# A change to a kernel

A Trainium2 kernel in raw Bass. Each change is traced through the code before it is run; then its result is given, and at the end why.

## The inputs

From the reference program:

~~~python
kernel_name = 'mk_gnn_preln_d4_gnn_r32_34ef06'
~~~

The reference program's inputs, by name, type and shape:

~~~text
x: float32 [3125, 256]
src: int32 [53125]
dst: int32 [53125]
edge_attr_4: float32 [53125, 4]
edge_attr_64: float32 [53125, 64]
L0_gnn_gamma: float32 [256]
L0_gnn_beta: float32 [256]
L0_gnn_W1: float32 [256, 256]
L0_gnn_a_src1: float32 [4, 64]
L0_gnn_a_dst1: float32 [4, 64]
L0_gnn_b1: float32 [256]
L0_gnn_W2: float32 [256, 256]
L0_gnn_a_src2: float32 [8, 32]
L0_gnn_a_dst2: float32 [8, 32]
L0_gnn_b2: float32 [256]
L0_gnn_Wu: float32 [512, 256]
L0_gnn_bu: float32 [256]
L1_gnn_mlp_w: float32 [5, 512, 256]
L1_gnn_mlp_b: float32 [5, 256]
L1_gnn_ew1: float32 [5, 1, 128]
L1_gnn_ew2: float32 [5, 3, 128]
L1_gnn_bn_g: float32 [5, 256]
L1_gnn_bn_b: float32 [5, 256]
L2_gnn_W: float32 [256, 256]
L2_gnn_b: float32 [256]
L3_gnn_W1: float32 [256, 576]
L3_gnn_b1: float32 [256]
L3_gnn_W2: float32 [256, 256]
L3_gnn_b2: float32 [256]
L3_gnn_W_ih: float32 [768, 256]
L3_gnn_b_ih: float32 [768]
L3_gnn_W_hh: float32 [768, 256]
L3_gnn_b_hh: float32 [768]
~~~

## The kernel

This version passes the check below. Parts that the changes do not touch are left out, as marked.

~~~python
from contextlib import ExitStack
import numpy as np
import concourse.bass as bass
from concourse import mybir
F32 = mybir.dt.float32
F16 = mybir.dt.float16
BF16 = mybir.dt.bfloat16
I32 = mybir.dt.int32
U32 = mybir.dt.uint32
ALU = mybir.AluOpType
ACT = mybir.ActivationFunctionType
AX = mybir.AxisListType
ET = mybir.EngineType
P = 128
N = 3125
NT = -(-N // P)
NP = NT * P
D = 256
E = 53125
CH = -(-E // P)
EP = CH * P
U = 4
GR = 128
NB = 4
S = GR * NB
GROUPS = S // U
CHX = CH + U
SL = 440
assert SL >= CH + NT - 1 and S >= CH + NT - 1 + NT * (U - 1) - (U - 1) and GROUPS % 4 == 0
# ... lines 30 to 36 stand in the diff
CT = GROUPS * CS
ROUNDS = GROUPS // 4
AT = 256
HALVES = 512
CARRY, AT_BITS = 512, 3
WIDE = 4 * CS * WD
# ... lines 43 to 49 stand in the diff
HW = 16
HD = 512
HEAD = HD // HW + 1
SUMS = HW * HEAD
ROW = SUMS + 4
HALF = ROW // 2
PLAN_CHUNKS = 34
ED = 64
PADSRC, PADDST = NP - 1, 4095
# ... lines 59 to 70 left out
PIECES = (0, 1) + tuple(range(PT, NT + 1, PT))
LAG = 3
LO = 2048.0
FEAT, FEAT_LO = NP - 64, NP - 32
# ... lines 75 to 79 left out
class Order:
    def __init__(self, engine, semaphore):
        self.engine, self.semaphore, self.base, self.n = engine, semaphore, 0, 0
    def did(self, instruction):
        instruction.then_inc(self.semaphore, 1)
        self.n += 1
        return self.n
    def need(self, n):
        self.engine.wait_ge(self.semaphore, self.base + n)
    def link(self, instruction):
        self.need(self.did(instruction))
    def skip(self, n):
        self.engine.nop().then_inc(self.semaphore, n)
        self.n += n
        return self.n
    def begin(self, per, first=0):
        self.start, self.per = self.base + self.n - first * per, per
    def enter(self, i):
        self.base, self.n = self.start + i * self.per, 0
    def leave(self, rounds):
        assert self.n == self.per, (self.n, self.per)
        self.base, self.n = self.start + rounds * self.per, 0
# ... lines 102 to 107 left out
def read_registers(nc, table, at, count, engine, top):
    _, values = nc.values_load_multi_w_load_instructions(
        table[0:1, bass.ds(at, count)], engines=[engine], min_val=0, max_val=top,
        skip_runtime_bounds_check_because="the table is clamped to this range when it is made")
    return values
def program(nc, a, out):
    top = ExitStack()
    with top:
# ... lines 116 to 127 left out
        def is_first(j):
            return isinstance(j, int) and j == 0
# ... lines 130 to 143 left out
        group_table = sb("group_table", [1, GROUPS], I32)
# ... lines 145 to 151 left out
        dinv_dram, dinv_out = dram("dinv_dram", [NP], F32), sem("dinv_out", True)
# ... lines 153 to 159 left out
        waits_passed = sem("waits_passed", True)
# ... lines 161 to 183 left out
        attr4_step = sb("attr4_step", [P, S, 4], F32, early)
# ... lines 185 to 190 left out
        count_dram = dram("count_dram", [NP, PITCH], F16)
# ... lines 192 to 196 left out
        with ExitStack() as ctx:
# ... lines 198 to 200 left out
            with nc.Block() as block:
                @block.sync
                def _(sp):
                    for rows, name, there in ((dst_raw, "dst", dst_in), (src_raw, "src", raw_in)):
                        sp.dma_start(rows[:], a[name][0:EP].rearrange("(b p e) -> p b e", b=KB, p=KP)).then_inc(there, 16)
                    sp.dma_start(next_raw[:].unsqueeze(2), a["dst"][P:P + EP].rearrange("(b p e) -> p b e", b=KB, p=KP)[:, :, 0:1]).then_inc(heads_in, 16)
# ... lines 207 to 226 left out
        def norm_vector(dve, name, source):
            order, var_ready, root_ready, scales_ready = (sem(name + x) for x in ("_order", "_var_ready", "_root_ready", "_scales_ready"))
# ... lines 229 to 269 left out
        def apply_tiles(source, target, ready):
            for t in range(NT):
                nc.scalar.activation(target[:, t, :], source[:, t, :], ACT.Relu, bias=shift[:, t:t + 1], scale=rstd[:, t:t + 1]).then_inc(ready, 1)
        with_acc = top.enter_context(ExitStack())
        acc = sb("acc", [P, NT, ROW], F32, with_acc)
# ... lines 275 to 281 left out
        with ExitStack() as ctx:
# ... lines 283 to 321 left out
            heads = acc[:, 16, 0:CH]
# ... lines 323 to 364 left out
            with nc.Block() as block:
                @block.gpsimd
                def _(pool):
# ... lines 368 to 370 left out
                    nc.gpsimd.iota(step_no_i, pattern=[[1, CT]], base=0, channel_multiplier=0).then_inc(iotas_made, 1)
                    nc.gpsimd.iota(iota_key_i[:], pattern=[[1, NT], [NT, WD]], base=0, channel_multiplier=0).then_inc(iotas_made, 1)
# ... lines 373 to 377 left out
                    for b in range(NB):
                        for rows, name in ((srcrow[:, b, :], "src"), (dstrow[:, b, :], "dst"),
                                           (attrrow[:, b].rearrange("p e c -> p (e c)"), "attr4")):
                            table = a[name].rearrange("(c e) -> c e", c=CHX) if name != "attr4" else \
# ... lines 382 to 470 left out
                def _(dve):
# ... lines 472 to 569 left out
                    flat = [KP, KB, P]
# ... lines 571 to 621 left out
                    flat = [GR, NB, P]
# ... lines 623 to 643 left out
                def _(act):
# ... lines 645 to 656 left out
                    for n in range(6):
                        at = slice(n % 2 * (CT // 2), (n % 2 + 1) * (CT // 2))
                        act.wait_ge(turned_ready, n + 1)
                        nc.scalar.copy((key_step, lo_step, window)[n // 2][:, at], turned[n % 4][0:(P, P, 1)[n // 2], 0:CT // 2]).then_inc(key_taken, 1)
        with ExitStack() as ctx:
# ... lines 662 to 768 left out
            with nc.Block() as block:
                @block.scalar
                def _(act):
                    for t in range(NT):
                        if t >= 2:
                            act.wait_ge(zT_ps, t - 1)
                        nc.scalar.activation(zs[:, t % 2, :], h0[:, t, :], ACT.Identity, bias=shift[:, t:t + 1],
                                             scale=rstd[:, t:t + 1]).then_inc(z_ready, 1)
# ... lines 777 to 797 left out
                def _(dve):
# ... lines 799 to 802 left out
                    for t in range(NT):
# ... lines 804 to 806 left out
                        own = acc[:, t, 0:SUMS].rearrange("p (h c) -> p h c", h=HW)
# ... lines 808 to 814 left out
                def _(sp):
                    sp.dma_start(dinv_dram.rearrange("(t p) -> p t", p=P), dinv[:]).then_inc(dinv_out, 16)
                    for t in range(NT):
                        sp.wait_ge(score_out, t + 1)
                        sp.dma_start(att_dram[t * P:(t + 1) * P, :], acc[:, t, :]).then_inc(rows_out, 16)
# ... lines 820 to 822 left out
        def rounds(engine, work):
            for k in range(4):
                work(k, k, 0)
            with engine.Fori(1, GROUPS // 4 - 1) as i:
                for k in range(4):
                    work(i * 4 + k, k, i)
            for k in range(4):
                work(GROUPS - 4 + k, k, GROUPS // 4 - 1)
        def within(j, ahead):
            return not isinstance(j, int) or j + ahead < GROUPS
        with ExitStack() as ctx:
# ... lines 834 to 836 left out
            with ExitStack() as inner:
                idx = [sb(f"idx{r}", [P, U], I32, inner) for r in range(4)]
                rows = [sb(f"rows{r}", [P, U, ROW], F32, inner) for r in range(4)]
# ... lines 840 to 851 left out
                taken = x_sb[:].bitcast(F16)
# ... lines 853 to 855 left out
                best = sb("best", [P, HW], F32, inner)
                fall = [sb(f"fall{q}", [P, HW], F32, inner) for q in range(2)]
                scale = [sb(f"scale{q}", [P, HW], F32, inner) for q in range(2)]
                p_out = ps("p_out", [P, 2, 512], F32, inner)
                counts = ps("counts", [P, CS * AT], F32, inner)
# ... lines 861 to 863 left out
                p_node = ps("p_node", [P, 512], F32, inner)
                p_top = p_node[:, 0:U * (HW + 1)].rearrange("p (u h) -> p u h", u=U)
                p_tab = p_node[:, P:P + 2 * U * HW].rearrange("p (u h) -> p u h", u=U)
# ... lines 867 to 877 stand in the diff
                    return rows[r][:, :, 0:SUMS].rearrange("p u (h c) -> p u h c", h=HW)[:, :, :, HEAD - 1]
                with nc.Block() as block:
                    @block.sync
                    def _(sp):
                        def work(g, k, i):
                            q = k % 2
                            if not (isinstance(g, int) and g < 2):
                                sp.wait_ge(run_ready, g - 1)
                                sp.wait_ge(hotT_ready, g - 1)
                                sp.nop().then_inc(waits_passed, 1)
                            for u in range(U):
                                sp.dma_start(pen[q][u * HW:(u + 1) * HW, :],
                                             pen_dram[bass.ds(g * (U * P) + u * P, P)].partition_broadcast(HW)).then_inc(rep_in[q], 16)
# ... lines 891 to 915 stand in the diff
                        def indices(g, r):
                            nc.scalar.copy(idx[r][:], src_step[:, bass.ds(g * U, U)]).then_inc(idx_ready, 1)
                        def take_scores(g, r, i):
                            act.wait_ge(rows_in[r], i * 64 + 64)
                            if not (isinstance(g, int) and g == 0):
                                act.wait_ge(turned_in, g)
# ... lines 922 to 928 stand in the diff
                                m = nc.scalar.activation(away[:, u, :], iota_row[:], ACT.Abs, bias=column(dl_step, g * U + u), scale=-1.0)
                            m.then_inc(away_ready, 1)
                            act.wait_ge(away_ready, g + 1)
                            nc.scalar.activation(hot[r][:], away[:], ACT.Relu, bias=1.0, scale=-1.0).then_inc(hot_ready, 1)
                        def node_hot(g, q, n):
                            act.wait_ge(rep_in[q], n * 80 + 80)
                            if not is_first(g):
                                act.wait_ge(tab_ready, g)
                            nc.scalar.activation(apart[:], dl_rep[q][:], ACT.Abs, bias=pidx[:, 0:1], scale=-1.0).then_inc(apart_ready, 1)
                            act.wait_ge(apart_ready, g + 1)
# ... lines 939 to 944 stand in the diff
                        def evacuate(b, n, r):
                            act.wait_ge(counted, n)
# ... lines 947 to 953 stand in the diff
                                           ).then_inc(evacuated, 1)
                        def work(j, k, i):
                            act.wait_ge(arg_ready, j + 1)
                            nc.scalar.activation(slots(k), zz[:], ACT.Exp).then_inc(weight_ready, 1)
                            if within(j, 2):
                                take_scores(j + 2, *after(k, i, 2))
                            if within(j, 1):
                                r, n = after(k, i, 1)
                                node_hot(j + 1, r % 2, n * 2 + r // 2)
                            if within(j, 2):
                                edge_hot(j + 2, (k + 2) % 4)
                            if within(j, 4):
                                indices(j + 4, k)
                            if within(j, 1):
                                rescale(j + 1, (k + 1) % 2)
                            evacuate(j, j + 1, i if k == 0 else None)
                            if isinstance(j, int) and j == 3:
                                act.wait_ge(blank_ready, 2)
                                act.dma_start(rec_dram[0:SL * P, :].rearrange("(p n r) c -> p n (r c)", p=P, r=BLANK),
                                              blank[:].rearrange("p r c -> p (r c)").unsqueeze(1).broadcast_to([P, SL // BLANK, BLANK * REC])
                                              ).then_inc(blank_out, 16)
# ... lines 975 to 982 left out
                        rounds(act, work)
                    @block.gpsimd
                    def _(pool):
                        def gather(r, u):
# ... lines 987 to 1000 stand in the diff
                            for u in range(U):
# ... lines 1002 to 1008 stand in the diff
                        def turn(g):
                            pe.wait_ge(scores_ready, g + 1)
                            if not is_first(g):
                                pe.wait_ge(rhs_ready, g)
                            pe.nop().then_inc(waits_passed, 1)
                            nc.tensor.transpose(p_in, scores[:], ident[:]).then_inc(turned_in, 1)
                        def turn_back(g):
                            pe.wait_ge(run_ready, g + 1)
                            if not is_first(g):
# ... lines 1018 to 1020 left out
                        def node_tops(g, r):
                            pe.wait_ge(rhs_ready, g + 1)
                            pe.wait_ge(hot_ready, g + 1)
                            if not is_first(g):
                                pe.wait_ge(arg_ready, g)
# ... lines 1026 to 1028 left out
                        def look_up(g, tile):
                            pe.wait_ge(hotT_ready, g + 1)
                            pe.wait_ge(hi_ready, g + 1)
                            if not is_first(g):
                                pe.wait_ge(arg_ready, g)
# ... lines 1034 to 1036 left out
                            m.then_inc(tab_ready, 1)
                        def add_up(j, k, u):
                            pe.wait_ge(msg_ready, j * U + u + 1)
                            if u == 0 and not is_first(j):
                                pe.wait_ge(added, j)
# ... lines 1042 to 1049 stand in the diff
                            if not is_first(j):
                                pe.wait_ge(evacuated, j)
                            for v in range(CS * AT // HALVES):
                                nc.tensor.matmul(counts[:, v * HALVES:(v + 1) * HALVES], ident16[:], nothing[:], start=True, stop=False,
                                                 skip_group_check=True)
                        def carry(at):
                            nc.tensor.matmul(counts[:, 0:WC].rearrange("p (k d) -> p k d", d=WD), ident16[:], taken[:, :, bass.ds(at, WD)],
# ... lines 1057 to 1060 left out
                        def work(j, k, tiles):
# ... lines 1062 to 1064 left out
                            (word,) = read_registers(nc, step_word, j, 1, ET.PE, 2 ** 24 - 1)
# ... lines 1066 to 1071 left out
                            pe.wait_ge(hots_ready, j + 1)
                            for v in range(CS):
                                m = count(q, v, at_word(word, v))
                            m.then_inc(counted, 1)
# ... lines 1076 to 1088 left out
                        def body(i, last):
                            tiles = read_registers(nc, group_table, i * 4 + 1, 3 if last else 4, ET.PE, NT - 1)
                            for k in range(4):
                                work(i * 4 + k, k, tiles)
                        pe.wait_ge(empty_ready, 1)
# ... lines 1094 to 1096 left out
                        look_up(0, read_registers(nc, group_table, 0, 1, ET.PE, NT - 1)[0])
                        turn(1)
                        body(0, False)
                        with pe.Fori(1, GROUPS // 4 - 1) as i:
                            body(i, False)
                        body(GROUPS // 4 - 1, True)
                    @block.vector
                    def _(dve):
# ... lines 1105 to 1107 left out
                        own_slots = acc[:, :, 0:SUMS].rearrange("p t (h c) -> p t h c", h=HW)[:, :, :, HEAD - 1]
                        o.link(TT(hi, own_slots, lo, ALU.add))
                        o.did(nc.vector.memset(own_slots, 1.0))
                        o.did(nc.vector.memset(acc[:, :, SUMS:], 0.0))
# ... lines 1112 to 1119 stand in the diff
                            nc.vector.tensor_tensor_scan(run[:], pen[q][:], p_in, -BIG, ALU.add, ALU.max).then_inc(run_ready, 1)
                        def run_ends(g):
                            grp = bass.ds(g * U, U)
                            dve.wait_ge(run_turned, g + 1)
                            TS(rhs[:, :, HW], last_step[:, grp], PRESENT, None, ALU.mult)
                            TT(rhs[:, :, 0:HW], p_run, last_step[:, grp].unsqueeze(2).broadcast_to([P, U, HW]), ALU.mult).then_inc(rhs_ready, 1)
# ... lines 1126 to 1128 left out
                        def node_max():
                            return TT(found[:], p_top[:, :, 0:HW], absent[:].unsqueeze(2).broadcast_to([P, U, HW]), ALU.add)
                        def group_max():
                            return nc.vector.tensor_reduce(best[:], found[:].rearrange("p u h -> p h u"), AX.X, ALU.max)
                        def with_own(tile):
                            return TT(best[:], best[:], flat(tab[:, bass.ds(tile, 1), 0:HW]), ALU.add)
# ... lines 1135 to 1138 left out
                        def falls(g, q, tile):
                            TT(fall[q][:], flat(tab[:, bass.ds(tile, 1), HW:]), best[:], ALU.subtract).then_inc(fall_ready, 1)
                        def new_top(g, tile):
                            dve.wait_ge(fall_ready, g + 1)
                            TT(flat(tab[:, bass.ds(tile, 1), HW:]), best[:], best[:], ALU.max).then_inc(hi_ready, 1)
                        def count_hots(g, q, first, last):
                            for v in range(first, last):
                                TS(lo_hot[q][:, v, :], iota_bf[:], column(lo_step, g * CS + v), None, ALU.is_equal)
                                one = TS(key_hot[q][:, v, :], iota_key[:], column(key_step, g * CS + v), None, ALU.is_equal)
                            if last == CS:
                                one.then_inc(hots_ready, 1)
                        def edge_places(k, i):
                            if k == 0:
                                return TS(own_tile[:], src_tile[:], column(iota_row, i), None, ALU.is_equal)
                            if k == 1:
                                return nc.vector.tensor_tensor_scan(run_place[:], own_tile[:], own_tile[:], column(offset, i), ALU.add, ALU.max)
                            if k == 2:
                                return TT(run_place[:], run_place[:], own_tile[:], ALU.mult)
                            return TT(place_sum[:], place_sum[:], run_place[:], ALU.add)
                        def weigh(j, k, u):
# ... lines 1159 to 1192 stand in the diff
                            weigh(j, k, 0)
                            if not ahead:
                                for u in range(1, U):
# ... lines 1196 to 1207 stand in the diff
                            o.need(n)
                            n = o.did(with_own(tile_after))
# ... lines 1210 to 1228 stand in the diff
                        o.link(no_edge(0))
                        o.link(node_max())
                        o.link(group_max())
# ... lines 1232 to 1235 left out
                        new_top(0, tile)
                        count_hots(0, 0, 0, CS)
                        run_up(1, 1, 0)
# ... lines 1239 to 1256 stand in the diff
            with ExitStack() as inner:
                den = sb("den", [P, NT, HW], F32, inner)
                val = sb("val", [P, 5, HD], F32, inner)
# ... lines 1260 to 1277 left out
                with nc.Block() as block:
# ... lines 1279 to 1354 left out
                    def _(pe):
# ... lines 1356 to 1382 left out
                        for part, n in ((p_val[0], 4), (p_val[1], 2)):
                            first = 0 if n == 4 else 2 * D
# ... lines 1385 to 1391 left out
        with ExitStack() as ctx:
# ... lines 1393 to 1457 left out
            (turned, rest_ready, high_ready, low_ready, sums, low_out, agg_ready, news, new_ready, chunk_used, scales_ready,
             var_ready, root_ready, bn_order, scaled, w_loaded, new_taken, top_loaded) = (sem("l_" + x) for x in (
# ... lines 1460 to 1466 left out
            def load_chunk(sp, l, i, q):
                sp.wait_ge(chunk_used, l * NC + i * 2 + q + 1)
                sp.nop().then_inc(waits_passed, 1)
# ... lines 1470 to 1503 left out
            with nc.Block() as block:
# ... lines 1505 to 1541 left out
                def _(pe):
                    pe.nop().then_inc(chunk_used, 2)
                    with pe.Fori(0, LAYERS) as l:
                        pe.wait_ge(w_loaded, l * 16)
                        for t in range(NT + LAG):
                            if t < NT:
                                if t in PIECES:
                                    pe.wait_ge(scaled, l * (len(PIECES) - 1) + PIECES.index(t) + 1)
# ... lines 1550 to 1572 left out
                def _(act):
                    act.nop().then_inc(new_ready, 2)
                    def take_new(l, c):
                        act.wait_ge(news, l * (2 * NC) + c * 2 + 2)
                        for m in range(2):
                            act.wait_ge(new_taken, l * (2 * NC) + c * 2 + m + 3)
                            act.nop().then_inc(waits_passed, 1)
                            nc.scalar.activation(hT[:, m, bass.ds(c * W, W)], node_sum[m][:], ACT.Relu,
                                                 bias=bn_tab[:, bass.ds(l, 1), 0, m]).then_inc(new_ready, 1)
                    def norm_piece(piece):
                        own = slice(PIECES[piece] * P, min(PIECES[piece + 1] * P, FEAT))
                        for m in range(2):
                            r = nc.scalar.activation(hT[:, m, own], hT[:, m, own], ACT.Relu, bias=bn_rs[:, 2, m:m + 1],
                                                     scale=bn_rs[:, 1, m:m + 1])
# ... lines 1587 to 1675 left out
        with ExitStack() as ctx:
# ... lines 1677 to 1682 left out
            rows = [sb(f"g_rows{q}", [P, NP], F16, ctx) for q in range(2)]
# ... lines 1684 to 1763 left out
            with nc.Block() as block:
# ... lines 1765 to 1785 left out
                def _(pe):
                    def work(t, q, i):
                        pe.wait_ge(rowsT_in[q], i * 16 + 16)
                        pe.wait_ge(x_added, t + 1)
                        for k in range(NT):
                            m = nc.tensor.matmul(p_conv[q % 2][:].rearrange("p n d -> p (n d)"), rowsT[q][:, k, :],
                                                 hw_parts[:, k].rearrange("p n d -> p (n d)"), start=(k == 0), stop=(k == NT - 1))
                        m.then_inc(conv_ready, 1)
# ... lines 1794 to 1796 left out
                def _(act):
# ... lines 1798 to 1806 left out
                    def work(t, q, i):
                        count_row(t + 1, (q + 1) % 2, i * 2 + (q + 1) // 2)
                        low_sums(t, q, i)
# ... lines 1810 to 1813 left out
                def _(dve):
                    dve.nop().then_inc(x_added, 2)
                    o = Order(dve, g_order)
                    def finish(t, q):
# ... lines 1818 to 1824 left out
                        own = x_sb[:, bass.ds(t, 1), :].rearrange("p o d -> p (o d)")
                        nc.vector.scalar_tensor_tensor(own, sum_sb[q][:], inv_deg[q][:, 0:1], own, ALU.mult, ALU.add).then_inc(x_added, 1)
                    def work(t, q, i):
                        o.enter(t)
                        finish(t, q % 2)
# ... lines 1830 to 1834 left out
        with ExitStack() as ctx:
# ... lines 1836 to 1842 left out
            with ExitStack() as inner:
                row_parts = sb("row_parts", [P, NT, 3, D], BF16, inner)
                attr_w = sb("attr_w", [P, D], F32, inner)
                with ExitStack() as inmost:
# ... lines 1847 to 1852 left out
                    applied, turned, taken, products, row_ready, col_ready, col_out, w_zero, high_ready, rest_ready, mid_ready = (
                        sem("m_" + x) for x in ("applied", "turned", "taken", "products", "row_ready", "col_ready", "col_out", "w_zero",
                                                "high_ready", "rest_ready", "mid_ready"))
                    with nc.Block() as block:
# ... lines 1857 to 1907 left out
                        def _(dve):
# ... lines 1909 to 1913 left out
                            for t in range(NT + 2):
# ... lines 1915 to 1919 left out
                                if 1 <= t <= NT:
                                    dve.wait_ge(high_ready, t)
                                    own = row_f[:, (t - 1) % 4, :]
# ... lines 1923 to 1953 left out
                with nc.Block() as block:
# ... lines 1955 to 1973 left out
                    def _(pool):
                        def gather(g, q):
                            pool.wait_ge(idx_ready, g + 3)
                            pool.wait_ge(pre_added, g + 1)
                            pool.nop().then_inc(waits_passed, 1)
                            for u in range(4):
                                nc.gpsimd.indirect_dma_start(
                                    col_rows[q][:, u, :], None, col_dram,
                                    bass.IndirectOffsetOnAxis(ap=idx[q][:, u:u + 1].bitcast(U32), axis=0)).then_inc(rows_in[q], 16)
# ... lines 1983 to 1987 left out
                    def _(pe):
# ... lines 1989 to 1999 left out
                        def products(g, q, i, tiles):
                            pe.wait_ge(turned_sb, g + 1)
                            pe.wait_ge(pre_added, g + 1)
                            for v in range(2):
                                for half in range(2):
                                    own = slice(half * ED, (half + 1) * ED)
# ... lines 2006 to 2116 left out
                        def work(g, q, i, tiles, slot, n):
                            choose(g + 2, q, i + 1, slot, n)
                            sum_parts(g + 1, 1 - q, i + q)
                            add_sums(g, q, tiles)
# ... lines 2121 to 2150 left out
            stored = sem("stored")
# ... lines 2152 to 2169 left out
                    def store(t, q, i):
                        pool.wait_ge(rows_ready, t + 1)
                        pool.nop().then_inc(waits_passed, 1)
                        pool.dma_start(out[bass.ds(t * P, P), :], x_sb[:, bass.ds(t, 1), :].rearrange("p o d -> p (o d)")).then_inc(stored, 16)
# ... lines 2174 to 2187 left out
                    def work(t, q, i):
                        if not (isinstance(t, int) and t == NT - 1):
                            pe.wait_ge(copies, t + 1)
                            turn(t + 1, 1 - q)
                        pe.wait_ge(slot_ready, t + 1)
                        pe.wait_ge(rz_ready, t)
                        pe.wait_ge(tanh_in, t)
                        for k in range(2):
                            nc.tensor.matmul(p_rz[q][:], hslot[q][:, k, :], wh[:, k, 0:2 * D], start=(k == 0), stop=False)
                        for k in range(2):
                            nc.tensor.matmul(p_n[q][:, D:], hslot[q][:, k, :], wh[:, k, 2 * D:], start=(k == 0), stop=(k == 1))
                        pe.wait_ge(copies, t + 2)
                        for k in range(2):
                            nc.tensor.matmul(p_rz[q][:], aggT[q][:, k, :], wi[:, k, 0:2 * D], start=False, stop=(k == 1))
                        for k in range(2):
                            r = nc.tensor.matmul(p_n[q][:, 0:D], aggT[q][:, k, :], wi[:, k, 2 * D:], start=(k == 0), stop=(k == 1))
                        r.then_inc(gates_ps, 1)
# ... lines 2205 to 2214 left out
                    def work(t, q, i):
                        left = NT - t if isinstance(t, int) else NT
                        if left > 1:
                            take_sums(t + 1, 1 - q)
                        act.wait_ge(rz_ready, t + 2)
                        nc.scalar.activation(gates[q][:], gates[q][:], ACT.Sigmoid).then_inc(rz_done, 1)
                        if left > 2:
                            take_state(t + 2, q)
                        act.wait_ge(tanh_in, t + 2)
                        nc.scalar.activation(cand[q][:, 0:D], cand[q][:, 0:D], ACT.Tanh).then_inc(tanh_done, 1)
# ... lines 2225 to 2236 left out
                    def work(t, q, i):
                        o.enter(t)
                        left = NT - t if isinstance(t, int) else NT
                        if left > 2:
                            dve.wait_ge(turns, t + 1)
                            copy_sums(t + 2, q)
                        o.did(STT(gates[q][:], b2[:, 0:2 * D], column(degsrc, t), bh[:, 0:2 * D], ALU.mult, ALU.add))
                        o.did(STT(cand[q][:, 0:D], b2[:, 2 * D:], column(degsrc, t), bi[:, 2 * D:], ALU.mult, ALU.add))
                        dve.wait_ge(gates_ps, t + 2)
                        o.need(o.n)
                        TT(gates[q][:], p_rz[q][:], gates[q][:], ALU.add).then_inc(rz_ready, 1)
                        TT(cand[q][:, 0:D], p_n[q][:, 0:D], cand[q][:, 0:D], ALU.add)
                        o.link(TT(cand[q][:, D:], p_n[q][:, D:], bh[:, 2 * D:], ALU.add))
                        dve.wait_ge(rz_done, t + 1)
                        o.link(TT(cand[q][:, D:], cand[q][:, D:], gates[q][:, 0:D], ALU.mult))
                        TT(cand[q][:, 0:D], cand[q][:, 0:D], cand[q][:, D:], ALU.add).then_inc(tanh_in, 1)
                        dve.wait_ge(tanh_done, t + 1)
                        own = x_sb[:, bass.ds(t, 1), :].rearrange("p o d -> p (o d)")
                        o.did(TT(own, own, cand[q][:, 0:D], ALU.add))
                        o.link(TT(cand[q][:, D:], h3[:, bass.ds(t, 1), :].rearrange("p o d -> p (o d)"), cand[q][:, 0:D], ALU.subtract))
                        o.link(TT(cand[q][:, D:], cand[q][:, D:], gates[q][:, D:], ALU.mult))
                        TT(own, own, cand[q][:, D:], ALU.add).then_inc(rows_ready, 1)
# ... lines 2259 to 2278 left out
    def padded(array, rows, fill=0):
# ... lines 2280 to 2299 left out
~~~

## The check

Each version is built for the chip and then run in the instruction-level simulator with its race detector on. The run must end, and the outputs must be finite and agree with the reference within bounds. A version can fail by a data race, a semaphore race, a deadlock, NaN or inf, wrong values, a read of memory that it has not written, or a refusal by the build. The simulator fills memory that was never written with NaN and refuses most reads of bytes that still belong to an earlier tile. The race detector takes semaphore waits and drains, with what follows from them, as order. Queue order serves between TensorE's matmuls and transposes, except in the row-tile case below; on another engine it does not order a compute instruction's write after an earlier compute instruction's read, whatever the distance. It also counts as data races, when nothing orders them, two engines on one PSUM bank and 32-partition quadrant, reads included; two matmuls from different row tiles of one tiling mode into one bank and quadrant; and two Pool instructions in which different Q7 cores both read or both write the same 16 partitions, the cores being counted from each operand's start partition. A wait on an engine's compute instruction covers its earlier compute instructions. Most reads of SBUF or PSUM bytes last written under another tensor's name are refused, padding included.

## Change 1, to the kernel above

~~~diff
--- before.py
+++ after.py
@@ -30,7 +30,8 @@
 KB = 4
 KP = CH // KB
 PRESENT = 2.0 ** 100
-PER = 11
+PER = 10
+PIECE = (0, 7, 13, 19, 25)
 WD = 10
 WC = WD * NT
 CS = 6
@@ -43,7 +44,7 @@
 PITCH = 3584
 TENTH, TENTH_BITS = 3277, 15
 assert KP * KB == CH and WC <= AT and WIDE + WD <= AT and CT % 2 == 0 and CT // 2 <= 512
-assert CT >= CH + -(-NP // WD) and (CT - CH + 1) * WD <= PITCH and 4096 * TENTH < 2 ** 24
+assert CT >= CH + -(-NP // WD) and (CT - CH - 4 * CS + 1) * WD + AT <= PITCH and PIECE[-1] == NT and 4096 * TENTH < 2 ** 24
 HJ = 425
 HP = E // HJ
 HB = 17
@@ -867,11 +868,11 @@
                 rows_in = [sem(f"a_rows_in{r}") for r in range(4)]
                 rep_in = [sem(f"a_rep_in{q}") for q in range(2)]
                 (idx_ready, scores_ready, turned_in, run_ready, run_turned, rhs_ready, hot_ready, away_ready, tops, fall_ready, hi_ready,
-                 scale_ready, hotT_ready, tab_ready, arg_ready, weight_ready, msg_ready, sums_ready, added,
+                 scale_ready, hotT_ready, tab_ready, arg_ready, weight_ready, msg_ready, summed, scaled, added,
                  hots_ready, counted, evacuated, empty_ready, x_out, stored, apart_ready, g_order) = (sem("a_" + x) for x in (
                      "idx_ready", "scores_ready", "turned_in", "run_ready", "run_turned", "rhs_ready", "hot_ready", "away_ready", "tops",
                      "fall_ready", "hi_ready", "scale_ready", "hotT_ready", "tab_ready", "arg_ready", "weight_ready", "msg_ready",
-                     "sums_ready", "added", "hots_ready", "counted", "evacuated", "empty_ready", "x_out", "stored", "apart_ready", "order"))
+                     "summed", "scaled", "added", "hots_ready", "counted", "evacuated", "empty_ready", "x_out", "stored", "apart_ready", "order"))
                 def heads(ap):
                     return ap.rearrange("p (h c) -> p h c", h=HW)
                 def slots(r):
@@ -891,25 +892,33 @@
                             sp.dma_start(dl_rep[q][:], dl_dram[bass.ds(g * U, U), :].partition_broadcast(P)).then_inc(rep_in[q], 16)
                             if isinstance(g, int) and g == 1:
                                 sp.dma_start(x_dram, x_sb[:]).then_inc(x_out, 16)
-                            if k == 3 and not is_first(i):
-                                store(i - 1, i)
-                        def store(r, i):
-                            sp.wait_ge(evacuated, i * 4)
+                            if not (isinstance(i, int) and i < 2):
+                                store(i - 2, PIECE[k], PIECE[k + 1], i * 64 + (k * 16 - 112))
+                        def store(r, first, last, before):
+                            sp.wait_ge(evacuated, r * 4 + 4)
                             sp.nop().then_inc(waits_passed, 1)
-                            sp.wait_ge(stored, i * 16)
+                            sp.wait_ge(stored, before)
                             sp.nop().then_inc(waits_passed, 1)
                             table = store_table[:].rearrange("o r v -> o (r v)")
-                            (to,) = read_registers(nc, table, r * 2, 1, ET.SP, PITCH - WIDE)
+                            (to,) = read_registers(nc, table, r * 2, 1, ET.SP, PITCH - AT)
                             (side,) = read_registers(nc, table, r * 2 + 1, 1, ET.SP, AT)
-                            sp.dma_start(count_dram.rearrange("(k p) n -> p k n", p=P)[:, :, bass.ds(to, WIDE)],
-                                         taken[:, :, bass.ds(side, WIDE)]).then_inc(stored, 16)
+                            sp.dma_start(count_dram.rearrange("(k p) n -> p k n", p=P)[:, first:last, bass.ds(to, AT)],
+                                         taken[:, first:last, bass.ds(side, AT)]).then_inc(stored, 16)
                         sp.nop().then_inc(stored, 16)
-                        rounds(sp, work)
+                        for i in range(2):
+                            for k in range(4):
+                                work(i * 4 + k, k, i)
+                        with sp.Fori(2, ROUNDS - 1) as i:
+                            for k in range(4):
+                                work(i * 4 + k, k, i)
+                        for k in range(4):
+                            work(GROUPS - 4 + k, k, ROUNDS - 1)
                         sp.dma_start(wu[:], a["Wu"].rearrange("(k p) d -> p k d", k=4)).then_inc(c_in, 16)
                         for name, w in (("b1", slice(0, 256)), ("b2", slice(256, HD)), ("bu", slice(HD, HD + D))):
                             sp.dma_start(brow[:, w], a[name].partition_broadcast(P)).then_inc(c_in, 16)
-                        store(ROUNDS - 1, ROUNDS)
-                        sp.wait_ge(stored, ROUNDS * 16 + 16)
+                        for r in range(ROUNDS - 2, ROUNDS):
+                            store(r, 0, NT, (ROUNDS - 2) * 64 + (r - ROUNDS + 2) * 16 + 16)
+                        sp.wait_ge(stored, (ROUNDS - 2) * 64 + 48)
                         sp.dma_start(x_sb[:], x_dram).then_inc(x_back, 16)
                     @block.scalar
                     def _(act):
@@ -922,7 +931,7 @@
                             nc.scalar.copy(scores[:].rearrange("p (u h) -> p u h", u=U), slots(r)).then_inc(scores_ready, 1)
                         def edge_hot(g, r):
                             if not (isinstance(g, int) and g < 4):
-                                act.wait_ge(sums_ready, g - 3)
+                                act.wait_ge(summed, (g - 3) * U)
                             if not (isinstance(g, int) and g == 0):
                                 act.wait_ge(hot_ready, g)
                             for u in range(U):
@@ -939,6 +948,8 @@
                             nc.scalar.activation(hotT[:], apart[:], ACT.Relu, bias=1.0, scale=-1.0).then_inc(hotT_ready, 1)
                         def rescale(g, q):
                             act.wait_ge(fall_ready, g + 1)
+                            if not (isinstance(g, int) and g < 2):
+                                act.wait_ge(scaled, g - 1)
                             nc.scalar.activation(scale[q][:], fall[q][:], ACT.Exp).then_inc(scale_ready, 1)
                         def after(k, i, n):
                             return (k + n) % 4, i + (k + n) // 4
@@ -947,7 +958,7 @@
                             if is_first(b):
                                 act.wait_ge(empty_ready, 2)
                             if r is not None and not is_first(r):
-                                act.wait_ge(stored, r * 16)
+                                act.wait_ge(stored, r * 64 - 48)
                             (at,) = read_registers(nc, take_table[:].rearrange("o r k -> o (r k)"), b, 1, ET.Activation, HALVES - CS * WD)
                             nc.scalar.copy(taken[:, :, bass.ds(at, CS * WD)].rearrange("p k (v d) -> p v k d", v=CS),
                                            counts[:].rearrange("p (v c) -> p v c", v=CS)[:, :, 0:WC].rearrange("p v (k d) -> p v k d", d=WD)
@@ -987,14 +998,27 @@
                             nc.gpsimd.indirect_dma_start(
                                 rows[r][:, u, :], None, att_dram,
                                 bass.IndirectOffsetOnAxis(ap=idx[r][:, u:u + 1].bitcast(U32), axis=0)).then_inc(rows_in[r], 16)
-                        def work(j, k, i):
+                        def work(j, k, tiles):
                             if within(j, 3):
                                 pool.wait_ge(idx_ready, j + 4)
-                                if not is_first(j):
-                                    pool.wait_ge(sums_ready, j)
+                                for u in range(U):
+                                    if not is_first(j):
+                                        pool.wait_ge(summed, j * U - (U - 1 - u))
+                                    pool.nop().then_inc(waits_passed, 1)
+                                    gather((k + 3) % 4, u)
+                            scale_sums(j, k % 2, tiles[k])
+                        def scale_sums(j, q, tile):
+                            pool.wait_ge(scale_ready, j + 1)
+                            pool.nop().then_inc(waits_passed, 1)
+                            if not is_first(j):
+                                pool.wait_ge(added, j)
                                 pool.nop().then_inc(waits_passed, 1)
-                                for u in range(U):
-                                    gather((k + 3) % 4, u)
+                            own = heads(acc[:, bass.ds(tile, 1), 0:SUMS].rearrange("p o s -> p (o s)"))
+                            nc.gpsimd.tensor_tensor(own, own, scale[q][:].unsqueeze(2).broadcast_to([P, HW, HEAD]), ALU.mult).then_inc(scaled, 1)
+                        def body(i):
+                            tiles = read_registers(nc, group_table, i * 4, 4, ET.Pool, NT - 1)
+                            for k in range(4):
+                                work(i * 4 + k, k, tiles)
                         nc.gpsimd.memset(nothing[:], 0.0).then_inc(empty_ready, 1)
                         for g in range(3):
                             pool.wait_ge(idx_ready, g + 1)
@@ -1002,7 +1026,10 @@
                                 gather(g, u)
                         pool.wait_ge(x_out, 16)
                         nc.gpsimd.memset(x_sb[:], 0.0).then_inc(empty_ready, 1)
-                        rounds(pool, work)
+                        body(0)
+                        with pool.Fori(1, ROUNDS - 1) as i:
+                            body(i)
+                        body(ROUNDS - 1)
                         pool.wait_ge(blank_out, 16)
                     @block.tensor
                     def _(pe):
@@ -1042,8 +1069,7 @@
                             for side in range(2):
                                 m = nc.tensor.matmul(p_out[:, side, 0:HALF], hot[k][:, u, :], rows[k][:, u, side * HALF:(side + 1) * HALF],
                                                      start=(u == 0), stop=(u == U - 1))
-                            if u == U - 1:
-                                m.then_inc(sums_ready, 1)
+                            m.then_inc(summed, 1)
                         def clear(j):
                             if isinstance(j, int) and j == 1:
                                 pe.wait_ge(empty_ready, 2)
@@ -1112,8 +1138,6 @@
                         o.link(STT(hi, hi, 0.2, hi, ALU.mult, ALU.max))
                         def flat(ap):
                             return ap.rearrange("p o s -> p (o s)")
-                        def over(ap, n):
-                            return ap.unsqueeze(2).broadcast_to([P, HW, n])
                         def run_up(g, q, i):
                             dve.wait_ge(rep_in[q], i * 80 + 80)
                             dve.wait_ge(turned_in, g + 1)
@@ -1159,34 +1183,33 @@
                             row = heads(rows[k][:, u, 0:SUMS])
                             TT(row[:, :, 0:HEAD - 1], row[:, :, 0:HEAD - 1], row[:, :, HEAD - 1:].broadcast_to([P, HW, HEAD - 1]),
                                ALU.mult).then_inc(msg_ready, 1)
-                        def scale_sums(j, q, tile):
-                            dve.wait_ge(scale_ready, j + 1)
-                            if not is_first(j):
-                                dve.wait_ge(added, j)
-                            own = heads(flat(acc[:, bass.ds(tile, 1), 0:SUMS]))
-                            return o.did(TT(own, own, over(scale[q][:], HEAD), ALU.mult))
                         def add_sums(j, tile):
-                            dve.wait_ge(sums_ready, j + 1)
+                            dve.wait_ge(scaled, j + 1)
+                            dve.wait_ge(summed, j * U + U)
                             own = flat(acc[:, bass.ds(tile, 1), :]).rearrange("p (s n) -> p s n", s=2)
                             TT(own, own, p_out[:, :, 0:HALF], ALU.add).then_inc(added, 1)
-                        def work(j, k, i, tile_before, tile_after):
+                        def work(j, k, i, tile_before, tile_after, places):
                             o.enter(j)
                             q = k % 2
                             before, ahead = not is_first(j), within(j, 1)
                             dve.wait_ge(rows_in[k], i * 64 + 64)
                             dve.wait_ge(tab_ready, j + 1)
                             n = o.did(TT(zz[:], p_tab[:, :, 0:HW], slots(k), ALU.add))
+                            TT(rows[k][:, :, SUMS:], attr4_step[:, bass.ds(j * U, U), :], rows[k][:, :, SUMS:], ALU.mult)
                             o.need(n)
                             n = o.did(STT(zz[:], zz[:], 0.2, zz[:], ALU.mult, ALU.max))
+                            if ahead:
+                                if before:
+                                    dve.wait_ge(counted, j)
+                                count_hots(j + 1, 1 - q, 0, 1)
                             o.need(n)
                             n = o.did(TT(zz[:], zz[:], p_tab[:, :, HW:], ALU.subtract))
-                            TT(rows[k][:, :, SUMS:], attr4_step[:, bass.ds(j * U, U), :], rows[k][:, :, SUMS:], ALU.mult)
+                            if ahead:
+                                count_hots(j + 1, 1 - q, 1, 2)
                             o.need(n)
                             TS(zz[:], zz[:], 0.0, None, ALU.min).then_inc(arg_ready, 1)
-                            n = scale_sums(j - 1, 1 - q, tile_before) if before else o.skip(1)
                             if ahead:
                                 run_ends(j + 1)
-                            o.need(n)
                             if before:
                                 add_sums(j - 1, tile_before)
                             dve.wait_ge(weight_ready, j + 1)
@@ -1196,12 +1219,10 @@
                                     weigh(j, k, u)
                                 return
                             n = o.did(no_edge(j + 1))
-                            if before:
-                                dve.wait_ge(counted, j)
-                            count_hots(j + 1, 1 - q, 0, 1)
+                            count_hots(j + 1, 1 - q, 2, 3)
                             o.need(n)
                             n = o.did(node_max())
-                            count_hots(j + 1, 1 - q, 1, 2)
+                            count_hots(j + 1, 1 - q, 3, 4)
                             o.need(n)
                             n = o.did(group_max())
                             weigh(j, k, 1)
@@ -1210,19 +1231,19 @@
                             weigh(j, k, 2)
                             o.need(n)
                             n = o.did(bent())
-                            o.did(edge_places(k, i))
+                            if places:
+                                o.did(edge_places(k, i))
                             o.need(n)
                             n = o.did(top_of(tile_after))
-                            count_hots(j + 1, 1 - q, 2, 3)
+                            count_hots(j + 1, 1 - q, 4, 5)
                             o.need(n)
                             falls(j + 1, 1 - q, tile_after)
-                            count_hots(j + 1, 1 - q, 3, 4)
                             new_top(j + 1, tile_after)
                             weigh(j, k, 3)
-                            count_hots(j + 1, 1 - q, 4, CS)
+                            count_hots(j + 1, 1 - q, 5, CS)
                             if within(j, 2):
                                 run_up(j + 2, q, (i + (k + 2) // 4) * 2 + (k + 2) % 4 // 2)
-                            assert o.n == PER
+                            assert o.n == PER - (not places)
                         tile = read_registers(nc, group_table, 0, 1, ET.DVE, NT - 1)[0]
                         run_up(0, 0, 0)
                         run_ends(0)
@@ -1239,18 +1260,20 @@
                         o.begin(PER)
                         tiles = (None, *read_registers(nc, group_table, 0, 5, ET.DVE, NT - 1))
                         for k in range(4):
-                            work(k, k, 0, tiles[k], tiles[k + 2])
-                        with dve.Fori(1, GROUPS // 4 - 1) as i:
-                            tiles = read_registers(nc, group_table, i * 4 - 1, 6, ET.DVE, NT - 1)
-                            for k in range(4):
-                                work(i * 4 + k, k, i, tiles[k], tiles[k + 2])
+                            work(k, k, 0, tiles[k], tiles[k + 2], True)
+                        for first, last, places in ((1, NT, True), (NT, ROUNDS - 1, False)):
+                            if not places:
+                                o.leave(first * 4)
+                                o.begin(PER - 1, first * 4)
+                            with dve.Fori(first, last) as i:
+                                tiles = read_registers(nc, group_table, i * 4 - 1, 6, ET.DVE, NT - 1)
+                                for k in range(4):
+                                    work(i * 4 + k, k, i, tiles[k], tiles[k + 2], places)
                         tiles = (*read_registers(nc, group_table, GROUPS - 5, 5, ET.DVE, NT - 1), None)
                         for k in range(4):
-                            work(GROUPS - 4 + k, k, GROUPS // 4 - 1, tiles[k], tiles[k + 2])
+                            work(GROUPS - 4 + k, k, GROUPS // 4 - 1, tiles[k], tiles[k + 2], False)
                         o.need(o.n)
                         tile = tiles[4]
-                        n = scale_sums(GROUPS - 1, 1, tile)
-                        o.need(n)
                         add_sums(GROUPS - 1, tile)
                         dve.wait_ge(added, GROUPS)
                         nc.vector.tensor_copy(F_sb[:], acc[:, :, SUMS:].rearrange("p t c -> p c t"))
~~~

### Trace

1. The hunks in order.
 - Constants: PER 11→10; PIECE = (0,7,13,19,25); the PITCH assert changes.
 - Semaphores: `sums_ready` is split into `summed` (one per u), and `scaled` is new.
 - SP: one WIDE store per round becomes four AT-wide pieces, two rounds late, on `stored`.
 - ACT: `edge_hot` waits `summed`; `rescale` waits `scaled`; `evacuate` waits `stored >= r*64-48`.
 - Pool: each gather waits `summed` per u; `scale_sums` moves here from DVE and writes `acc`.
 - PE: `add_up` increments `summed` for each u.
 - DVE: `scale_sums` is removed, count_hots calls move earlier, and the loop is split at NT by `places`.

2. Constants. N=3125 gives NT=25, NP=3200, CH=ceil(53125/128)=416, S=512, GROUPS=128, ROUNDS=32. CS=6, CT=768, WD=10, WC=250, WIDE=240, AT=256. The assert is (768-416-24+1)*10+256 = 3290+256 = 3546 ≤ 3584. PIECE[-1]=25=NT. WIDE stays in use in the old assert: 240+10 ≤ 256. Both hold.

3. Does the AT-wide store remain inside `taken`? The side start reaches at most AT=256, so side+AT ≤ 512. `carry` reads `taken` elsewhere, and `CARRY = 512` marks a region beyond the halves. `taken` is the bitcast of x_sb, [P,25,256] F32 → 512 F16 per row. Thus 512 columns are in range, and the slice is [0,256) or [256,512) if side is 0 or 256. The memset of x_sb initialises all of it.

4. Are overlapping DRAM stores ordered? Rounds advance less than AT, so consecutive AT-wide windows overlap. Zero or carried columns past WIDE may be stored by an earlier round and must be overwritten later. Pieces split rows at 7, 13, 19, 25, so pieces of one round are disjoint. Piece k of round r must follow piece k of r-1. The call at round i, piece k waits `before = i*64+k*16-112`. At i=2,k=0 this is 16, the initial nop; k=1 gives 32, k=2 48, k=3 64; i=3,k=0 gives 80. After n previous pieces, stored can reach 16+16n; piece number 4(i-2)+k gives 16+64i-128+16k = 64i+16k-112. Each store therefore waits for all earlier stores, so only one DMA is in flight and intermediate counts cannot be confused.

5. The final stores: after the loop rounds 2..31, rounds 0..29 are stored in pieces, 120 of them, stored = 16+1920 = 1936. r=30 waits 30*64+0+16 = 1936. r=31 waits 1952. The final wait is 1920+48 = 1968 = 16+122*16. They agree. `store(r,...)` waits evacuated r*4+4; during round i the store of i-2 waits 4(i-1). SP at g=4i+k has waited run_ready for g-1, so this can lag without a cycle: evacuation of round i-2 needs groups up to 4i-5, which need pen only up to about 4i-3, already issued.

6. ACT's evacuate wait: at first tile b=4r, r≥1, stored ≥ 64r-48. r=1 gives 16, met by the nop. r=2 gives 80, that is four pieces, all of round 0. Round 2 reuses the half of round 0, and round 0's store is in SP round i=2, pieces at g=8..11. Is that a deadlock? ACT in work(8) calls evacuate(8), waiting on the piece issued by SP in work(11), after SP waits `run_ready >= g-1 = 10` and `hotT_ready >= 10`. run_up(10) runs on DVE at the end of work(8), making run_ready 11; at the time evacuate(8) is blocked, what is done must be followed.

7. SP's work at g=11 needs run_ready ≥ 10, i.e. run_up(9), at the end of DVE work(7). It needs hotT_ready ≥ 10, node_hot(9), called in ACT work(8) before evacuate(8). node_hot(9) needs rep_in for g=9, issued earlier, and tab_ready ≥ 9, look_up(8). So all waits at g=11 are met before evacuate(8) blocks. Pen DMAs at 8..11 are issued before each store. The store waits evacuated ≥ 4, done. No cycle at round 2; round r repeats with the same offsets. For the last, r=31: 64*31-48 = 1936 = all of rounds 0..29, and those come from SP round 31, g=124..127; g=127 needs run_ready 126 and hotT_ready 126, node_hot(125) in ACT work(124). Met.

8. Is a half free of stale data when an older round's store is delayed? Round r+1 writes the other half, and round r+2 waits. PE's `carry` reads `taken` too; carry lines are partly left out. Columns beyond the round's WIDE lie in the same half. A store of [side, side+256) of round r reads while ACT writes round r+1. If side were unaligned to a half, a race would appear; the store_table maker is left out. `side` bound AT with the width AT fits only halves 0 and 256, and evacuations are bound by HALVES-60. Stale columns 240..255 from round r-2 within a half would land in DRAM at to+240.., and must be overwritten by the next round's window. With the offset inside the half at most WD slack (`WIDE + WD <= AT`), the next round starts no more than 240 columns on, and its window reaches past. The last window's surplus lies past every real node when CT covers NP. Previously, `to` was bound by PITCH - WIDE and `side` by AT.

9. Does the old table give side in the middle of a half? The bound of side was AT and width WIDE, so side+WIDE ≤ 496. HALVES-CS*WD = 452 bounds the take slots. The old side range 0..256 with width 240 fits a start at 0 or 256 exactly; a half-offset start of 10 would give 266 and break the bound. The table's making is unchanged, and it is consistent with side ∈ {0,256}. Then round r writes side..side+239 at most, and columns 240..255 are never written after the memset: they remain zero. Zeros at to+240.. are overwritten by the next store, ordered by step 4.

10. Pool `scale_sums`. The tensor_tensor mult has SBUF operands, start partition 0, legal on GpSimd. `acc` is written by Pool after `added >= j`, which covers DVE's add of j-1 and earlier acc accesses. The first one waits `scale_ready >= 1`; does j=0 scale exist before? The old code scaled every j through j-1 in work plus the final one, so group 0 was scaled too. rescale(0) must be in the ACT prologue, since the old scale_sums(0) waited scale_ready 1. The DVE memset of acc slots precedes fall_ready, hence ordered. `acc` also feeds DVE tab? `own_slots` reads are setup only.

11. DVE add_sums(j) waits `scaled >= j+1`, the Pool instruction. Pool order j: gathers j+3 wait idx_ready j+4 and summed j*U-(3-u), i.e. 4j-3..4j. summed 4j is add_up(j-1) complete: msgs of j-1, weigh(j-1,3) on DVE. Those do not depend on Pool j. DVE work(j) needs scaled j at add_sums(j-1): Pool work(j-1) needs added j-1, done in DVE work(j-1). PE add_up(j) u=0 waits added j. No cycle. The gather into rows[(k+3)%4] overwrites rows of j-1: slice u is read by matmul, and attr TT, slots reads on DVE. weigh for u precedes summed; the attr multiply precedes weigh 0; edge `take_scores(j-1)` was before. Closed, since a wait on msg_ready's successor covers earlier DVE work.

12. Pool core conflicts: consecutive Pool tensor_tensors read and write the same partitions per core, start 0, and j is separated by the added wait anyway. The operands of the indirect gathers start at partition 0 too. `scale[q]` reuse: ACT rescale(g) waits scaled ≥ g-1, i.e. group g-2 read. `apart` is untouched. For rescale(j+1) in ACT work(j): scaled ≥ j, Pool work(j-1); that needs scale_ready j, rescale(j-1), earlier. Fine. edge_hot(g) waits summed (g-3)*4, i.e. group g-4 summed. Equal to the old meaning.

13. DVE order count: zz TT, STT, subtract = 3; no_edge, node_max, group_max = 6; with_own 7; bent 8; edge_places 9; top_of 10. PER=10, matching the removed scale_sums; without places 9. Group 0 and the last no longer need skip(1). In the last work, j=127 has `not ahead` and returns after three; nothing enters after it, and o.need(o.n) is 3. Leave asserts n == per: before o.leave(100), the loop body's last o.n = 10 equals per 10; base becomes start+100*10. begin(9, 100*1)? The call is begin(PER-1, first*4): start = base - 100*9, enter(100) gives that same base again. After the second loop, enter(i) continues with start+i*9. Correct.

14. edge_places skipped for i≥25: own_tile compared with column(iota_row, i), i tile index 0..24, so NT trips suffice. Old trips to 31 compared no valid tile (PADSRC is in tile 24). The offsets beyond 24 add nothing. `place_sum` consumers need last edge_places at j=99, well before the end. Equivalent.

15. count_hots(j+1) moved before arg_ready waits counted j. PE counted j is from work(j-1): does PE's count(j-1) precede something needing DVE's arg of j? In PE work(j-1) the count needs hots_ready j, from DVE work(j-2), and precedes or follows unseen `look_up(j)` and add_up lines. Count j-1 also needs evacuated j-1, from ACT work(j-2). evacuate is unconditional on DVE j. PE work(j-1) items before count may include turn(j+1), whose scores_ready j+2 is from ACT work(j-1), after its exp only; turn waits rhs_ready j+1, from DVE run_ends(j+1), which is in DVE work(j), after the new counted wait.

16. Is that order real? PE's prologue does turn(1), so work(j) does turn(j+2); work(j-1) does turn(j+1) with rhs_ready ≥ j+1, run_ends(j), done in DVE work(j-1). So that wait is met before DVE work(j). DVE work(j) already waits tab_ready j+1, look_up(j), within PE work(j-1). add_up(j-1,3) needs weigh 3 of DVE work(j-1), and added j-1. Nothing in PE work(j-1) needs arg j. The hot buffers [1-q] of j+1 were read by count j-1, which is what counted j covers; at j=0 no use exists.

17. The riskiest access is Pool's new write of `acc`, closed by `pool.wait_ge(added, j)` and `dve.wait_ge(scaled, j + 1)`. Next is the in-order store chain, closed by `sp.wait_ge(stored, before)`. No fault surfaced; the unseen parts include the tables and PE's work order. The forecast is a pass.

Verdict before the run: it passes the check (chance of passing: 72 in 100).

### Result

The version passed the check. It also gave the right result on a Trainium2 chip.

## Why change 1 passed

A near version failed with a data race:

~~~text
RaceCondition: Single-core race (core 0)
READ(best) without proper synchronization with prior op WRITE(best) which is DVE instruction #3848, but this READ is only synchronized with DVE instructions through #3846.
Prior Instruction I-5570 : DVE TensorScalarPtr wait:S[a_order]>=R[DVE_tmp_5567] out=[dt.float32@best_set:[[16, 128], [1, 16]]] in=[dt.float32@best_set:[[16, 128], [1, 16]], 0.2, dt.float32@best_set:[[16, 128], [1, 16]]] op0=AluOpType.mult reverse0=False op1=AluOpType.max reverse1=False apply_transpose=False is_tensor_scalar_addr=False is_scalar_tensor_tensor=True is_tensor_tensor_scan=False negate_second_output=False  update:S[a_order]++1
[cut]
~~~

From that version to this one:

~~~diff
--- before.py
+++ after.py
@@ -1234,6 +1234,4 @@
                             if places:
                                 o.did(edge_places(k, i))
-                            else:
-                                o.skip(1)
                             o.need(n)
                             n = o.did(top_of(tile_after))
@@ -1246,5 +1244,5 @@
                             if within(j, 2):
                                 run_up(j + 2, q, (i + (k + 2) // 4) * 2 + (k + 2) % 4 // 2)
-                            assert o.n == PER
+                            assert o.n == PER - (not places)
                         tile = read_registers(nc, group_table, 0, 1, ET.DVE, NT - 1)[0]
                         run_up(0, 0, 0)
@@ -1265,4 +1263,7 @@
                             work(k, k, 0, tiles[k], tiles[k + 2], True)
                         for first, last, places in ((1, NT, True), (NT, ROUNDS - 1, False)):
+                            if not places:
+                                o.leave(first * 4)
+                                o.begin(PER - 1, first * 4)
                             with dve.Fori(first, last) as i:
                                 tiles = read_registers(nc, group_table, i * 4 - 1, 6, ET.DVE, NT - 1)
~~~

The place most easily broken is the late DVE work, where `places` is False and `edge_places` is dropped. There `n = o.did(bent())` is followed by `o.need(n)` and then `top_of(tile_after)`, which works on `best`. In this version nothing else increments `a_order` between them, so the wait can be met only by `bent`. `assert o.n == PER - (not places)` and the pair `o.leave(first * 4)`, `o.begin(PER - 1, first * 4)` keep the counts right with nine increments instead of ten.

The near version kept ten by `else: o.skip(1)`, a `nop` with an increment. The Trainium skill, on PSUM, says a sequencer waits only for earlier instructions to be dispatched, so a trailing nop's increment is no completion signal. The nop could meet the count that `o.need(n)` expected from `bent`. The message fits: the unsynchronised write is a mult by 0.2 then max on `best` with `update:S[a_order]++1`, likely `bent`; the reader, cut off, is likely `top_of`. With `edge_places`, the next increment comes from a later DVE engine instruction, and the check says a wait on an engine's compute instruction covers its earlier compute instructions. Whether the near version goes wrong on a chip was not run.

The Pool scaling of `acc` is held by `pool.wait_ge(added, j)` and `dve.wait_ge(scaled, j + 1)`.

The trace in hindsight. The forecast was right. Steps 10 to 12 close the Pool move, 4 to 7 the stores, and 13 the order counts. But step 13 checked only totals and never asked which instruction meets the wait between `bent` and `top_of`, the risk the near run shows.
False: step 13, "Group 0 and the last no longer need skip(1)": the old `if before else o.skip(1)` skipped for group 0 only.
Step 15, "rhs_ready j+1, from DVE run_ends(j+1)": `run_ends(j)` raises it to j+1, in work(j-1); step 16 corrects this.
Step 3, "`CARRY = 512` marks a region beyond the halves": by the step's own count a row of `taken` has 512 columns, so nothing of it lies beyond the halves.
Step 8, "fits only halves 0 and 256": a bound of AT and a width of AT keep any `side` from 0 to 256 within the 512 columns, so the bounds alone do not force a half.
Steps 8 and 9 rested on the unprinted tables, and 16 on the unprinted PE order; the passing result shows no fault from either for this input, but does not prove that `side` is only 0 or 256.

To carry over. When an instruction that increments a counting semaphore is made conditional, check that no nop's increment stands in for it between a producer and a wait on that count; adjust the per-trip count and base instead, and recount both.
